# A change to a kernel

A Trainium2 kernel in raw Bass. Each change is traced through the code before it is run; then its result is given, and at the end why.

## The inputs

From the reference program:

~~~python
kernel_name = 'mk_gnn_preln_d1_gnn_r8_e717e5'
_drawn_inputs = setup_inputs
def setup_inputs(seed: int=0):
    np.random.seed(seed)
    _w = jnp.asarray
    def _rec_inputs():
        import jax
        import jax.numpy as jnp
        _gk = jax.random.key(seed)
        x = -0.0003713 + 1 * jax.random.normal(jax.random.fold_in(_gk, 1), (6250, 128), jnp.float32)
        _s = jax.random.randint(jax.random.fold_in(_gk, 2), (100000,), 0, 6250, jnp.int32)
        _d = jax.random.randint(jax.random.fold_in(_gk, 3), (100000,), 0, 6250, jnp.int32)
        _loop = jnp.arange(6250, dtype=jnp.int32)
        src = jnp.concatenate([_s, _d, _loop])
        dst = jnp.concatenate([_d, _s, _loop])
        _o = jnp.argsort(dst, stable=True)
        src = src[_o]
        dst = dst[_o]
        edge_attr_64 = 0.000155561 + 1.00019 * jax.random.normal(jax.random.fold_in(_gk, 11), (206250, 64), jnp.float32)
        return (x, src, dst, edge_attr_64)
    x, src, dst, edge_attr_64 = _rec_inputs()
    def _L0_gnn_setup():
        import jax, jax.numpy as jnp
        import numpy as np
        N, E, D, ED = (12500, 75000, 128, 64)
        RMS_EPS = 1.1920929e-07
        DEG_POWER = 0.5
        key = jax.random.key(seed)
        ks = jax.random.split(key, 12)
        s = 0.05
        return {'x': jax.random.normal(ks[0], (N, D), jnp.float32), 'edge_index': jax.random.randint(ks[1], (2, E), 0, N, jnp.int32), 'edge_attr': jax.random.normal(ks[2], (E, ED), jnp.float32), 'W1n': jax.random.normal(ks[3], (D, D), jnp.float32) * s, 'b1n': jnp.zeros((D,), jnp.float32), 'W2n': jax.random.normal(ks[4], (D, D), jnp.float32) * s, 'b2n': jnp.zeros((D,), jnp.float32), 'W1e': jax.random.normal(ks[5], (ED, D), jnp.float32) * s, 'b1e': jnp.zeros((D,), jnp.float32), 'W2e': jax.random.normal(ks[6], (D, D), jnp.float32) * s, 'b2e': jnp.zeros((D,), jnp.float32), 'gin_eps': jnp.float32(0.0), 'rms_w': jnp.ones((D,), jnp.float32)}
    _L0_gnn_all = _L0_gnn_setup()
    _L0_gnn_in = {k: v for k, v in _L0_gnn_all.items() if k in ('W1n', 'b1n', 'W2n', 'b2n', 'W1e', 'b1e', 'W2e', 'b2e', 'gin_eps', 'rms_w')}
    del _L0_gnn_all
    return {'x': x, 'src': src, 'dst': dst, 'edge_attr_64': edge_attr_64, 'L0_gnn_W1n': _L0_gnn_in['W1n'], 'L0_gnn_b1n': _L0_gnn_in['b1n'], 'L0_gnn_W2n': _L0_gnn_in['W2n'], 'L0_gnn_b2n': _L0_gnn_in['b2n'], 'L0_gnn_W1e': _L0_gnn_in['W1e'], 'L0_gnn_b1e': _L0_gnn_in['b1e'], 'L0_gnn_W2e': _L0_gnn_in['W2e'], 'L0_gnn_b2e': _L0_gnn_in['b2e'], 'L0_gnn_gin_eps': _L0_gnn_in['gin_eps'], 'L0_gnn_rms_w': _L0_gnn_in['rms_w']}
def setup_inputs(seed=0):
    import zlib
    import numpy as np
    out = dict(_drawn_inputs(seed))
    spreads = {'L0_gnn_b1n': (0.0, 1.396),
     'L0_gnn_b2n': (0.0, 0.606),
     'L0_gnn_b1e': (0.0, 2.0),
     'L0_gnn_b2e': (0.0, 2.0),
     'L0_gnn_rms_w': (1.0, 0.2)}
    factors = {'edge_attr_64': 8.0, 'L0_gnn_W1e': 8.0, 'L0_gnn_W2e': 3.995}
    for name, (base, spread) in spreads.items():
        noise = np.random.default_rng([zlib.crc32(name.encode()), seed]).standard_normal(out[name].shape)
        drawn = base * np.exp(spread * noise) if base else spread * noise
        out[name] = jnp.asarray(drawn.astype(out[name].dtype))
    for name, factor in factors.items():
        out[name] = (out[name] * factor).astype(out[name].dtype)
    return out
~~~

## The kernel

This version passes the check below. Parts that the changes do not touch are left out, as marked.

~~~python
import concourse.bass as bass
from concourse import mybir
from contextlib import ExitStack
F32 = mybir.dt.float32
F16 = mybir.dt.float16
BF16 = mybir.dt.bfloat16
I32 = mybir.dt.int32
ALU = mybir.AluOpType
ACT = mybir.ActivationFunctionType
AX = mybir.AxisListType
# ... lines 11 to 18 stand in the diff
U = TS // 4
UNITS_D = [(0, 4), (4, 4), (8, 4), (12, 4), (16, 2)]
UNITS_G = [(0, 2), (2, 4), (6, 4), (10, 4), (14, 4)]
UD, UG = len(UNITS_D), len(UNITS_G)
UL = TD // 2
RL = 3
GROUP_AT = [0, 5, 10, 14]
S = -(-E // (128 * TS))
# ... lines 27 to 34 left out
NPASS = -(-N // W)
# ... lines 36 to 40 left out
ROW = 1 + D
XW = ROW + D
SLICE = 7
J = 2 * S
DIV, SHIFT = 2675, 17
assert all(n * DIV >> SHIFT == n // NBLK and n * DIV < 2 ** 24 for n in range(NB * NBLK))
ACCW = N + 2 * WIN
ROWP = -(-S * TD * 128 // 128)
MASKED = -4096.0
EPS_LN = 1e-5
EPS_RMS = 1.1920929e-07
def build(nc, t):
    ctx = ExitStack()
    with ctx:
        def sb(name, shape, dt=F32):
# ... lines 56 to 62 stand in the diff
        rel_s = sb("rel_s", [128, S, TS])
        rel_d = sb("rel_d", [128, S, TD])
        lo_h = sb("lo_h", [128, S, TD], F16)
        iota_l = sb("iota_l", [128, 128, LB], F16)
        hi_f = sb("hi_f", [128, S, TD])
        code = sb("code", [128, S, TD])
        s_parts = sb("s_parts", [128, LK], F16)
        off = sb("off", [128, 3, S])
        base_f = sb("base_f", [1, 2 * S])
        base_i = sb("base_i", [1, 2 * S], I32)
        npass_i = sb("npass_i", [1, 2], I32)
# ... lines 74 to 90 left out
        iota = sb("iota", [128, WIN])
# ... lines 92 to 100 left out
        nid_f = sb("nid_f", [128, J])
        nid_i = sb("nid_i", [128, 3, J], I32)
        nid_h = sb("nid_h", [128, 3, J], BF16)
# ... lines 104 to 118 left out
        x_sb = take(NBLK, D).rearrange("p (k d) -> p k d", k=NBLK)
        rows = take(NBLK, ROW).rearrange("p (k d) -> p k d", k=NBLK)
# ... lines 121 to 123 left out
        tile_oh = work[:, 0:J * XC // 2].bitcast(BF16).rearrange("p (j w t) -> p j w t", w=W, t=TD)
        low_of = take(128 * J // 2).bitcast(BF16).rearrange("p (n j) -> p n j", j=J)
        high_of = take(NBLK * J // 2).bitcast(BF16).rearrange("p (n j) -> p n j", j=J)
        iota_rep = acc[:, 0:128 * J // 2].bitcast(BF16).rearrange("p (n j) -> p n j", j=J)
# ... lines 128 to 134 left out
        dst_e, heads = temp(S * TS), temp(S * TS)
        src_d, src_row, src_row16 = temp(S * TD), temp(ROWP), temp(ROWP // 2).bitcast(F16)
        rel16 = temp(S * TS // 2).bitcast(F16)
        base_b = temp(2 * S)
        head_off = code[:, :, :].rearrange("p s t -> p (s t)")[:, 0:5 * S]
        def steps_of(ap, per):
            return ap.rearrange("p (s t) -> p s t", t=per)
        def split_sems(names, scope):
# ... lines 143 to 152 stand in the diff
            return [(dense, h[:, :, 0:4].unsqueeze(2).broadcast_to((128, S, 4, 4))),
                    (a[:, :, 16:TD], h[:, :, 0:2]),
                    (a[:, :, TD:TD + 2], h[:, :, TD:TD + 2]),
# ... lines 156 to 166 stand in the diff
            @block.sync
            def _(sp):
                for to, of in [(parts_f[:, 0, 0, :], t["b1e"]), (parts_f[:, 0, 1, :], t["b2n"]),
                               (b2e_b[:, :], t["b2e"].broadcast_to((128, D)))]:
                    sp.dma_start(to, of).then_inc(bias_in, 16)
                sp.dma_start(dst_e.bitcast(I32), t["dst_e"]).then_inc(dst_in, 16)
                sp.dma_start(heads.bitcast(I32), t["heads"].broadcast_to((128, S * TS))).then_inc(heads_in, 16)
                sp.dma_start(head_off.bitcast(I32), t["head_off"]).then_inc(edge_in, 16)
                sp.dma_start(base_b.bitcast(I32), t["base"].broadcast_to((128, 2 * S))).then_inc(edge_in, 16)
                sp.dma_start(src_row.bitcast(I32), t["src_row"]).then_inc(src_in, 16)
                sp.dma_start(src_d.bitcast(I32), t["src_d"]).then_inc(src_in, 16)
                weights = [
                    (w1n[:, :], t["W1n"]), (w1e[0:ED, :], t["W1e"]), (w1e[ED:2 * ED, :], t["W1e"]), (w2e[:, :], t["W2e"]),
                    (w2n[:, :], t["W2n"]), (rmsw_b[:, :], t["rms_w"].broadcast_to((128, D))),
                    (b2e_col[:, :], t["b2e"].rearrange("o d -> d o")), (b1n[:, :], t["b1n"].rearrange("o d -> d o")),
                    (eps1[:, :], t["eps"].broadcast_to((128, 1))),
                ]
                for to, of in weights:
                    sp.dma_start(to, of).then_inc(w_in, 16)
                sp.wait_ge(parts_ready, 1)
                for half in range(2):
                    for b in range(2):
                        for m in range(3):
                            row = half * ED + m
                            sp.dma_start(bias_split[row:row + 1, b, :].rearrange("o (g d) -> o g d", d=D),
                                         parts[:, b, m, :].unsqueeze(1).broadcast_to((1, 4, D))).then_inc(split_in, 16)
                sp.wait_ge(low_src_ready, 1)
# ... lines 194 to 219 stand in the diff
                act.wait_ge(mean_ready, 1)
                for k in range(*halves[1]):
                    ins = nc.scalar.activation(rows[:, k, 1:ROW], x_sb[:, k, :], ACT.Square, bias=stat[:, 1, k:k + 1],
                                               accum_out=stat[:, 2, k:k + 1])
                ins.then_inc(summed_sq, 1)
                def root(out, of, k):
                    act.wait_ge(squared, k)
                    nc.scalar.activation(out, of, ACT.Sqrt).then_inc(root_ready, 1)
                for j, (k0, k1) in enumerate(slices):
                    for h, (h0, h1) in enumerate(halves):
                        if k0 == h0:
                            root(stat[:, 3, h0:h1], stat[:, 2, h0:h1], h + 1)
                            act.wait_ge(scale_ready, h + 1)
                    for k in range(k0, k1):
                        ins = nc.scalar.activation(rows[:, k, 1:ROW], x_sb[:, k, :], ACT.Relu, bias=stat[:, 4, k:k + 1],
                                                   scale=stat[:, 3, k:k + 1])
                    ins.then_inc(normed, 1)
                root(stat[:, 1, :], deg[:, :], 3)
                act.wait_ge(low_src_out, 16)
                for j, (k0, k1) in enumerate(slices):
                    act.wait_ge(scaled, j + 1)
                    nc.scalar.activation(T16[:, k0:k1, 0:D], scaled_rows[:, k0:k1, :], ACT.Copy).then_inc(high_part, 1)
            @block.gpsimd
            def _(pool):
                def numbers(out, pattern, channel=0):
                    nc.gpsimd.iota(out, pattern=pattern, base=0, channel_multiplier=channel,
                                   allow_small_or_imprecise_dtypes=True).then_inc(consts, 1)
                numbers(part_f[:, :], [[0, 1]], 1)
                nc.gpsimd.memset(ones[:, :], 1.0).then_inc(consts, 1)
                numbers(iota[:, :], [[1, WIN]])
                pool.wait_ge(consts, 3)
                nc.gpsimd.affine_select(out=ident[:, :], in_=ones[:, :], compare_op=ALU.is_equal, fill=0.0, base=0,
                                        pattern=[[-1, 128]], channel_multiplier=1).then_inc(consts, 1)
# ... lines 253 to 259 stand in the diff
                    tail = rel[:, S - 1, TD + 2:TS].rearrange("p (i g) -> p i g", g=4)
                    parts_of = [(rel[:, S - 1, TD:TD + 2], left, [[-128 * GROUP_AT[1], 2]]),
                                (tail[:, :, 0:2], left - 128, [[-128, 4], [-128 * GROUP_AT[1], 2]]),
                                (tail[:, :, 2:4], left - 128 * GROUP_AT[2], [[-128, 4], [-128 * 4, 2]])]
                    for part, last, pattern in parts_of:
                        nc.gpsimd.affine_select(out=part, in_=part, compare_op=ALU.is_ge, fill=MASKED, base=last, pattern=pattern,
                                                channel_multiplier=-1).then_inc(masked, 1)
                pool.wait_ge(bias_in, 48)
                for j, (k0, k1) in enumerate(slices):
                    pool.wait_ge(normed, j + 1)
                    nc.gpsimd.tensor_tensor(rows[:, k0:k1, 1:ROW], rows[:, k0:k1, 1:ROW],
                                            b2e_b[:, :].unsqueeze(1).broadcast_to((128, k1 - k0, D)), ALU.add).then_inc(based, 1)
# ... lines 272 to 274 left out
            def _(pe):
                pe.wait_ge(consts, 4)
                pe.wait_ge(found, 1)
                for j in range(5):
                    mm = nc.tensor.matmul(bank[4][:, 0:1], ones_bf[:, :], outside[:, j:j + 1], start=j == 0, stop=j == 4)
                mm.then_inc(total_ready, 1)
                pe.wait_ge(w_in, 16 * 9)
                nc.tensor.matmul(bank[6][:, 0:1], w1n[:, :], b2e_col[:, :], start=True, stop=True).then_inc(b1n_ps, 1)
                def degree_pass(p):
                    pe.wait_ge(oh_ready, p + 1)
                    for j in range(J):
                        mm = nc.tensor.matmul(bank[5][0:XC, j:j + 1], tile_oh[:, j, :, :].rearrange("p w t -> p (w t)"), ones_bf[:, 0:1],
                                              start=True, stop=True)
                    mm.then_inc(counted, 1)
                    pe.wait_ge(spread_ready, p + 1)
                    for j in range(J):
                        mm = nc.tensor.matmul(bank[7][:, 0:NBLK], low_of[0:XC, :, j], high_of[0:XC, :, j], start=False, stop=j == J - 1,
# ... lines 292 to 295 left out
                pe.wait_ge(npass_ready, 1)
                n_pass = pe.value_load(npass_i[0:1, 0:1], min_val=1, max_val=NPASS)
                with pe.Fori(0, n_pass) as p:
                    degree_pass(p)
            @block.vector
            def _(v):
                n, n_roots = [0], [0]
                def step(ins):
# ... lines 304 to 310 stand in the diff
                v.wait_ge(consts, 1)
                pos_i = stat[:, 5, 0:4].bitcast(I32)
                nc.vector.tensor_scalar(stat[:, 5, 4:5], part_f[:, :], 9363.0, None, ALU.mult)
                nc.vector.tensor_copy(pos_i[:, 2:3], part_f[:, :])
                step(nc.vector.tensor_scalar(stat[:, 5, 5:6], part_f[:, :], 3641.0, None, ALU.mult))
                step(nc.vector.tensor_copy(pos_i[:, 0:2], stat[:, 5, 4:6]))
                nc.vector.tensor_scalar(pos_i[:, 2:3], pos_i[:, 2:3], GW - 1, None, ALU.bitwise_and)
# ... lines 318 to 324 left out
                v.wait_ge(bias_in, 48)
# ... lines 326 to 331 left out
                nc.vector.tensor_copy(parts[:, :, 2, :], left_f).then_inc(parts_ready, 1)
                top, bits = stat[:, 5, 8:9], stat[:, 5, 9:10]
                step(nc.vector.tensor_reduce(top, b2e_b[:, :], AX.X, ALU.max, apply_absolute_value=True))
                step(nc.vector.tensor_scalar(top, top, 12.0, None, ALU.add))
                step(nc.vector.tensor_scalar(bits.bitcast(I32), top.bitcast(I32), 0x7F800000, None, ALU.bitwise_and))
                step(nc.vector.tensor_copy(top, bits.bitcast(I32)))
                nc.vector.tensor_scalar(stat[:, 5, 11:12], top, float(14 << 23), None, ALU.subtract)
                step(nc.vector.tensor_scalar(stat[:, 5, 10:11], top, -1.0, float(254 << 23), ALU.mult, ALU.add))
# ... lines 340 to 347 stand in the diff
                for (out, _), (a, h) in zip(by_group(rel_flat, heads), by_group(dst_e, heads)):
                    ins = nc.vector.tensor_tensor(out, a, h, ALU.subtract)
                step(ins)
                nc.vector.tensor_reduce(extreme[:, 1:2], rel_flat, AX.X, ALU.min)
                nc.vector.tensor_reduce(extreme[:, 4:5], rel_flat, AX.X, ALU.max)
                v.wait_ge(edge_in, 32)
                nc.vector.tensor_copy(base_b, base_b.bitcast(I32))
                step(nc.vector.tensor_copy(head_off, head_off.bitcast(I32)))
                off_v = head_off[:, 0:3 * S].rearrange("p (a s) -> p a s", a=3)
                base_v = base_b.rearrange("p (s a) -> p a s", a=2)
                nc.vector.tensor_tensor(off[:, 0:2, :], off_v[:, 0:2, :], base_v[:, 0:1, :].broadcast_to((128, 2, S)), ALU.subtract)
                step(nc.vector.tensor_tensor(off[:, 2, :], off_v[:, 2, :], base_v[:, 1, :], ALU.subtract))
                flat_o = off[:, :, :].rearrange("p a s -> p (a s)")
                nc.vector.tensor_reduce(extreme[:, 2:3], flat_o, AX.X, ALU.min)
                step(nc.vector.tensor_reduce(extreme[:, 3:4], flat_o, AX.X, ALU.max))
                for j, (limit, op) in enumerate(((W / 2, ALU.is_gt), (0.0, ALU.is_lt), (0.0, ALU.is_lt),
                                                 (float(WIN - GW + 1), ALU.is_ge), (float(GW), ALU.is_ge))):
# ... lines 365 to 371 stand in the diff
                def scales(k0, k1):
                    part = slice(k0, k1)
                    mean_e, var_e, mean_o, var_o = [bn[:, part, i] for i in (1, 2, 4, 5)]
                    a, root, b, var = [stat[:, i, part] for i in (0, 3, 4, 2)]
                    nc.vector.tensor_tensor(b, mean_e, mean_o, ALU.add)
                    step(nc.vector.tensor_tensor(a, mean_e, mean_o, ALU.subtract))
                    step(nc.vector.tensor_tensor(a, a, a, ALU.mult))
# ... lines 379 to 381 left out
                def offsets(k0, k1):
                    part = slice(k0, k1)
                    a, root, b, var = [stat[:, i, part] for i in (0, 3, 4, 2)]
                    inverse_root(root, var, a)
                    if k0 == 0:
# ... lines 387 to 389 left out
                    ins.then_inc(scale_ready, 1)
# ... lines 391 to 400 left out
                late = slice(*halves[1])
                v.wait_ge(summed_x, 1)
                nc.vector.tensor_scalar(stat[:, 1, late], stat[:, 0, late], -1.0 / D, None, ALU.mult).then_inc(mean_ready, 1)
                v.wait_ge(total_ready, 1)
                step(nc.vector.tensor_scalar(fast[:, :], bank[4][:, 0:1], 0.0, None, ALU.is_equal))
                nc.vector.tensor_scalar(heads, heads, fast[:, 0:1], None, ALU.mult)
                step(nc.vector.tensor_scalar(npass_f[:, :], fast[:, :], float(1 - NPASS), float(NPASS), ALU.mult, ALU.add))
                for (out, _), (a, h) in zip(by_group(rel_flat, heads), by_group(dst_e, heads)):
# ... lines 409 to 412 left out
                nc.vector.tensor_tensor(dst_e, dst_e, heads, ALU.subtract).then_inc(rel_ready, 1)
                scales(*halves[0])
                v.wait_ge(rel_ready, 1)
                nc.vector.tensor_copy(rel_d[:, :, :], steps_of(dst_e, TS)[:, :, 0:TD]).then_inc(npass_ready, 1)
# ... lines 417 to 420 left out
                v.wait_ge(masked, 6)
                def degree_pass(p):
# ... lines 423 to 427 left out
                    pass_step(nc.vector.tensor_copy(rel16, dst_e))
                    rel_t = rel16.rearrange("p (j t) -> p j t", t=TD)
                    for w in range(W):
                        ins = nc.vector.tensor_scalar(tile_oh[:, :, w, :], rel_t, float(w), None, ALU.is_equal)
                    ins.then_inc(oh_ready, 1)
                    pass_step(nc.vector.tensor_scalar(nid_i[:, 0, :], nid_f[:, :], float(DIV), None, ALU.mult))
                    pass_step(nc.vector.tensor_scalar(nid_i[:, 1, :], nid_i[:, 0, :], SHIFT, None, ALU.arith_shift_right))
# ... lines 435 to 441 stand in the diff
                    nc.vector.tensor_tensor(low_of, nid_h[:, 0, :].unsqueeze(1).broadcast_to((128, 128, J)), iota_rep, ALU.is_equal)
                    v.wait_ge(counted, p + 1)
                    pass_step(nc.vector.tensor_copy(nid_h[0:XC, 2, :], bank[5][0:XC, 0:J]))
                    nc.vector.tensor_tensor(high_of[0:XC, :, :], high_of[0:XC, :, :],
                                            nid_h[0:XC, 2, :].unsqueeze(1).broadcast_to((XC, NBLK, J)), ALU.mult).then_inc(spread_ready, 1)
                    nc.vector.tensor_scalar(dst_e, dst_e, float(-W), None, ALU.add)
# ... lines 448 to 457 left out
                step(nc.vector.tensor_scalar(iota_s[:, :], iota[:, 0:GW], float(W), penalty[:, 0:1], ALU.is_ge, ALU.mult))
                nc.vector.tensor_tensor(iota_s[:, :], iota_s[:, :], iota[:, 0:GW], ALU.add)
                v.wait_ge(src_in, 32)
                flat = [b[:, :, :].rearrange("p s t -> p (s t)") for b in (code, lo_h, hi_f)]
                times_i = flat[0].bitcast(I32)
                row_i, row_f = src_row.bitcast(I32), src_row
                nc.vector.tensor_copy(row_f, row_i)
                step(nc.vector.tensor_copy(src_d, src_d.bitcast(I32)))
# ... lines 466 to 473 left out
                encode(nc, code, hi_f, rel_d, steps_of(heads[:, 0:S * TD], TD), step)
# ... lines 475 to 477 left out
                nc.vector.tensor_copy(rows[:, :, 0], stat[:, 1, :]).then_inc(s_written, 1)
                nc.vector.tensor_scalar(stat[:, 2, :], stat[:, 1, :], SCALE_S, None, ALU.mult).then_inc(deg_done, 1)
                step(nc.vector.tensor_scalar(stat[:, 0, :], stat[:, 1, :], x_scale[:, 0:1], None, ALU.mult))
                for j, (k0, k1) in enumerate(slices):
                    v.wait_ge(based, j + 1)
                    nc.vector.tensor_tensor(scaled_rows[:, k0:k1, :], rows[:, k0:k1, 1:ROW],
                                            stat[:, 0, k0:k1].unsqueeze(2).broadcast_to((128, k1 - k0, D)),
# ... lines 485 to 487 left out
                v.wait_ge(b1n_ps, 1)
# ... lines 489 to 491 left out
                for j, (k0, k1) in enumerate(slices):
                    v.wait_ge(high_part, j + 1)
                    nc.vector.tensor_tensor(T16[:, k0:k1, D:2 * D], scaled_rows[:, k0:k1, :], T16[:, k0:k1, 0:D], ALU.subtract)
                v.wait_ge(split_in, 16 * 12)
# ... lines 496 to 510 left out
        loop.idx = take(2, TG).bitcast(I32).rearrange("p (u t) -> p u t", u=2)
# ... lines 512 to 518 left out
        with nc.Fori(0, n_pass) as _:
            edge_pass(nc, t, loop, table, low_src, T16, acc, rel_s, rel_d, lo_h, iota_l, hi_f, code, s_parts, off, base_f, base_i,
                      x_scale, w1e, w2e, bias_split, ones_bf, iota, iota_s, iota_c, iota_h, part_f, bank, bank2)
        with ExitStack() as st:
            (staged, turned, scaled, combined, combT_ps, combT_ready, hidden_ps, hidden_ready, mlp_ps, out_ready,
             squared, ms_ready, rms_ready, inverse, normed, y_ready, stored, rows_in, rest_in, x_in) = split_sems(
                "staged turned scaled_sums combined combT_ps combT_ready hidden_ps hidden_ready mlp_ps out_ready "
                "squared ms_ready rms_ready inverse normed_out y_ready stored_out rows_in rest_in x_back", st)
            block = st.enter_context(nc.Block())
            G = 4
            GROUPS = -(-NBLK // G)
            def pair():
                return take(2, G, NB).rearrange("p (u g n) -> p u g n", u=2, g=G)
            o[0] = epilogue_from
            stage, comb, combT, hidT, squares = pair(), pair(), pair(), pair(), pair()
            turned_b, combT_b, hidden_b, mlp_b = [[bank[2 * i + u][:, :].rearrange("p (g n) -> p g n", g=G) for u in range(2)]
                                                  for i in range(4)]
            norm = sb("norm", [128, 3, 2, G])
            def blocks(e):
                return NBLK - e * G if isinstance(e, int) and e == GROUPS - 1 else G
            def cols(e):
                return bass.ds(e * G, blocks(e))
            def live(e):
                return not isinstance(e, int) or 0 <= e < GROUPS
            LAG = 3
            LOOP = (2, (GROUPS - 2) // 2)
            def chunks(eng, one, between=None):
                for s in range(2 * LOOP[0]):
                    one(s, s % 2)
                if between:
                    between()
                with eng.Fori(*LOOP) as i:
                    for u in range(2):
                        one(2 * i + u, u)
                for s in range(2 * LOOP[1], GROUPS + LAG):
                    one(s, s % 2)
            @block.scalar
            def _(act):
                def to_stage(e, u):
                    n = blocks(e)
                    nc.scalar.activation(stage[:, u, 0:n, :], acc[:, 0:NB * NBLK].rearrange("f (p k) -> f k p", k=NBLK)[:, cols(e), :],
                                         ACT.Copy).then_inc(staged, 1)
                def one(s, u):
                    if live(s - 2):
                        e = s - 2
                        act.wait_ge(out_ready, e + 1)
                        for g in range(blocks(e)):
                            blk = bass.ds(e * G + g, 1)
                            ins = nc.scalar.activation(squares[:, u, g, :], rows[:, blk, 1:ROW].rearrange("p o d -> p (o d)"),
# ... lines 568 to 574 left out
                    if live(s):
                        n = blocks(s)
                        act.wait_ge(combT_ps, s + 1)
                        nc.scalar.activation(combT[:, u, 0:n, :], combT_b[u][:, 0:n, :], ACT.Copy).then_inc(combT_ready, 1)
                    if live(s + 1):
                        to_stage(s + 1, 1 - u)
                    if live(s - 2):
# ... lines 582 to 588 stand in the diff
                    if live(s):
                        pe.wait_ge(staged, s + 1)
                        for g in range(blocks(s)):
                            mm = nc.tensor.transpose(turned_b[u][:, g, :], stage[:, u, g, :], ident[:, :])
                        mm.then_inc(turned, 1)
                    if live(s - 1):
                        m = blocks(s - 1)
# ... lines 596 to 611 left out
                chunks(pe, one)
            @block.vector
            def _(v):
                def one(s, u):
                    if live(s - 2):
                        m = blocks(s - 2)
                        v.wait_ge(mlp_ps, s - 1)
                        nc.vector.tensor_tensor(rows[:, cols(s - 2), 1:ROW], mlp_b[u][:, 0:m, :], rows[:, cols(s - 2), 1:ROW],
                                                ALU.add).then_inc(out_ready, 1)
                    if live(s):
                        n = blocks(s)
                        v.wait_ge(turned, s + 1)
                        nc.vector.tensor_tensor(comb[:, u, 0:n, :], turned_b[u][:, 0:n, :],
                                                rows[:, cols(s), 0:1].broadcast_to((128, n, D)), ALU.mult).then_inc(scaled, 1)
                        v.wait_ge(scaled, s + 1)
                        nc.vector.scalar_tensor_tensor(out=comb[:, u, 0:n, :], in0=rows[:, cols(s), 1:ROW], scalar=eps1[:, 0:1],
# ... lines 628 to 632 left out
                    if live(s - LAG):
                        e = s - LAG
                        v.wait_ge(rms_ready, e + 1)
                        nc.vector.reciprocal(norm[:, 2, 1 - u, 0:blocks(e)], norm[:, 1, 1 - u, 0:blocks(e)]).then_inc(inverse, 1)
                        v.wait_ge(inverse, e + 1)
                        for g in range(blocks(e)):
                            blk = bass.ds(e * G + g, 1)
                            out = rows[:, blk, 1:ROW].rearrange("p o d -> p (o d)")
# ... lines 641 to 651 stand in the diff
                                            ALU.add).then_inc(y_ready, 1)
                with pool.Fori(0, GROUPS - 1) as e:
                    one(e)
                one(GROUPS - 1)
            @block.sync
# ... lines 657 to 677 stand in the diff
    nc.all_engine_barrier()
    for s in sems:
        nc.sync.sem_clear(s)
    nc.all_engine_barrier()
def fetched(c, i):
    first, n = UNITS_G[i]
    return [j for j in range(first, first + n) if (c * TS + TILE_G[j]) * 128 < E]
# ... lines 685 to 688 left out
def steps(eng, one):
    for c in range(-1, S + 2):
        one(c, c % 2)
def encode(nc, code, hi_f, rel_d, inside, step):
    nc.vector.tensor_scalar(inside, rel_d[:, :, :], 0.0, None, ALU.is_ge)
    step(nc.vector.scalar_tensor_tensor(out=code[:, :, :], in0=hi_f[:, :, :], scalar=float(W), in1=rel_d[:, :, :],
                                        op0=ALU.mult, op1=ALU.add))
    step(nc.vector.scalar_tensor_tensor(out=inside, in0=rel_d[:, :, :], scalar=float(W), in1=inside, op0=ALU.is_lt, op1=ALU.mult))
    step(nc.vector.scalar_tensor_tensor(out=code[:, :, :], in0=code[:, :, :], scalar=1.0, in1=inside, op0=ALU.add, op1=ALU.mult))
    step(nc.vector.tensor_scalar(code[:, :, :], code[:, :, :], -1.0, None, ALU.add))
def column(c):
    return c if isinstance(c, int) else bass.ds(c, 1)
def edge_pass(nc, t, loop, table, low_src, T16, acc, rel_s, rel_d, lo_h, iota_l, hi_f, code, s_parts, off, base_f, base_i,
              x_scale, w1e, w2e, bias_split, ones_bf, iota, iota_s, iota_c, iota_h, part_f, bank, bank2):
# ... lines 703 to 706 left out
    with ExitStack() as st:
# ... lines 708 to 746 left out
        with nc.Block() as block:
            @block.sync
            def _(sp):
                def one(c, u):
                    if not live(c):
                        return
                    here = slice(c, c + 1) if isinstance(c, int) else bass.ds(c, 1)
# ... lines 754 to 756 left out
                    sp.dma_start(low_b[:, u, :], low_src[here, :].broadcast_to((128, TD * 128))).then_inc(low_in[u], 16)
# ... lines 758 to 766 left out
                steps(sp, one)
            @block.gpsimd
            def _(pool):
                def one(c, u):
# ... lines 771 to 773 left out
                    for i in range(UG):
# ... lines 775 to 777 left out
                        for j in fetched(c, i):
                            nc.gpsimd.indirect_dma_start(
                                out=edge_rows[:, u, j, 0:ROW], out_offset=None, in_=table,
                                in_offset=bass.IndirectOffsetOnAxis(ap=idx[:, u, j:j + 1], axis=0)).then_inc(gathered[u][i], 16)
                steps(pool, one)
# ... lines 783 to 787 left out
            def _(pe):
                def edge_mlp(c, u, k):
# ... lines 790 to 793 left out
                    for odd in range(2):
                        rowsof = slice(odd * ED, odd * ED + ED)
                        nc.tensor.matmul(z_bank[:, odd * 512:odd * 512 + 2 * D], ones_bf[rowsof, :],
                                         bias_split[rowsof, 0, 0:2 * D], start=True, stop=False)
                    for j in range(2):
                        for odd in range(2):
                            rowsof = slice(odd * ED, odd * ED + ED)
# ... lines 801 to 868 left out
                def one(c, u):
# ... lines 870 to 889 left out
                steps(pe, one)
            @block.scalar
            def _(act):
                def relu(c, u, k):
# ... lines 894 to 901 left out
                    if k >= UD - 1:
# ... lines 903 to 905 left out
                        mine.append((edge_rows[:, u, first:first + n, ROW:XW], z[:, :, 2 - n // 2:2, :]))
# ... lines 907 to 909 left out
                def keep_counts(c, u, p):
# ... lines 911 to 913 left out
                    nc.scalar.activation(
                        strip[:, u, :, 2 * p * W:2 * p * W + 2 * W].rearrange("p k (t w) -> p t k w", t=2),
                        pair_bank[:, :].rearrange("p (t n) -> p t n", t=2)[:, :, 0:CW].rearrange("p t (k w) -> p t k w", w=W),
                        ACT.Copy).then_inc(strip_ready, 1)
                def one(c, u):
                    if live(c - 1):
# ... lines 920 to 922 left out
                        nc.scalar.activation(sum_d, sum_d_ps, ACT.Copy).then_inc(sum_d_ready, 1)
                    for k in range(U):
                        if live(c - 1) and k == 5:
# ... lines 926 to 928 left out
                            nc.scalar.activation(sum_g, sum_g_ps, ACT.Copy).then_inc(sum_g_ready, 1)
                        if live(c - 1) and k == 7:
# ... lines 931 to 933 left out
                            nc.scalar.activation(turned, turned_bank, ACT.Copy).then_inc(turned_ready, 1)
# ... lines 935 to 938 left out
                steps(act, one)
            @block.vector
            def _(v):
# ... lines 942 to 948 left out
                def pair(c, u, p):
                    if not (isinstance(c, int) and c * NA + p < 2):
                        v.wait_ge(pair_ps, c * NA + (p - 1))
                    if 2 * p % LB == 0:
# ... lines 953 to 955 left out
                        nc.vector.tensor_tensor(low_oh[:, (u + 2 * p // LB) % 2, :, :], here.unsqueeze(1).broadcast_to((128, 128, LB)),
# ... lines 957 to 961 left out
                def equal(to, c, first, n):
# ... lines 963 to 965 left out
                    return nc.vector.tensor_tensor(to, here.unsqueeze(2).broadcast_to((128, n, GW)),
                                                   iota_s[:, :].unsqueeze(1).broadcast_to((128, n, GW)), ALU.is_equal)
                def pick_s(c, u, k):
                    v.wait_ge(looked, c * UL + (k + 1))
                    for j in range(2):
                        at_slot = slice(2 * k + j, 2 * k + j + 1)
# ... lines 972 to 980 left out
                def scale_dense(c, u, j):
                    first, n = UNITS_D[j]
                    here = slice(first, first + n)
                    v.wait_ge(s_ready, c * UL + UL)
                    v.wait_ge(equal_d, c * UD + (j + 1))
                    nc.vector.tensor_tensor(sel_d[:, here, :], sel_d[:, here, :], s_d[:, u, here].unsqueeze(2).broadcast_to((128, n, GW)),
# ... lines 987 to 992 left out
                def scale_gathered(c, u, i):
                    first, n = UNITS_G[i]
                    here = slice(first, first + n)
                    v.wait_ge(gathered[u][i], landings(c, u, i))
                    v.wait_ge(equal_g, c * UG + (i + 1))
                    nc.vector.tensor_tensor(sel_g[:, here, :], sel_g[:, here, :], edge_rows[:, u, here, 0:1].broadcast_to((128, n, GW)),
                                            ALU.mult).then_inc(sel_g_ready, 1)
                def at(c, which):
                    return v.value_load(base_i[0:1, 2 * c + which:2 * c + which + 1] if isinstance(c, int)
                                        else base_i[0:1, bass.ds(2 * c + which, 1)], min_val=0, max_val=N + W)
                def add_windows(c):
# ... lines 1004 to 1007 left out
                    nc.vector.tensor_tensor(acc[:, bass.ds(base_g, WIN)], acc[:, bass.ds(base_g, WIN)], win_g, ALU.add).then_inc(added, 1)
                    v.wait_ge(added, c * 2 + 1)
                    nc.vector.tensor_tensor(acc[:, bass.ds(base_d, WIN)], acc[:, bass.ds(base_d, WIN)], win_d, ALU.add).then_inc(added, 1)
                def keep_x(c):
# ... lines 1012 to 1014 left out
                    nc.vector.tensor_scalar(place[:, 0, :], iota[:, :], off[:, 0, column(c)].unsqueeze(1) if isinstance(c, int)
# ... lines 1016 to 1018 left out
                def places(c):
                    if not (isinstance(c, int) and c < 1):
                        v.wait_ge(win_g_ps, c)
                    for a, scale in ((1, 1.0 / SCALE_S), (2, 1.0)):
                        nc.vector.tensor_scalar(place[:, a, :], iota[:, :], off[:, a, column(c)].unsqueeze(1) if isinstance(c, int)
                                                else off[:, a, column(c)], scale, ALU.is_equal, ALU.mult).then_inc(place_ready, 1)
                def one(c, u):
# ... lines 1026 to 1060 left out
                steps(v, one)
                n = [0]
                def step(ins):
                    n[0] += 1
                    ins.then_inc(codes_ready, 1)
                    v.wait_ge(codes_ready, n[0])
# ... lines 1067 to 1069 left out
                nc.vector.tensor_copy(base_i[:, :], base_f[:, :])
                encode(nc, code, hi_f, rel_d, loop.scratch, step)
        clear(nc, every)
def kernel(**inputs):
    import numpy as _np
    import concourse.bacc as _bacc
    from concourse import mybir as _mybir
# ... lines 1077 to 1089 stand in the diff
    attr = _np.pad(_np.ascontiguousarray(inputs["edge_attr_64"]), ((0, EP - E), (0, 0))).reshape(S, TS, 128, ED)
    heads = dst[:, :, 0]
    dense = src[:, tile_of_slot[:TD], :]
    laid["dst_e"] = dst[:, tile_of_slot, :].transpose(2, 0, 1).reshape(128, S * TS)
    laid["heads"] = heads[:, tile_of_slot].reshape(1, S * TS)
    laid["src_d"] = dense.transpose(2, 0, 1).reshape(128, S * TD)
    laid["src_row"] = dense.reshape(128, ROWP)
    laid["src_g"] = src[:, tile_of_slot[TD:], :].transpose(0, 2, 1)
    laid["attr"] = attr[:, tile_of_slot].reshape(S, TS // 2, 2, 128, ED).transpose(0, 2, 4, 1, 3).reshape(S, 128, TS // 2, 128)
    of_x = heads[:, tile_of_slot[_np.minimum(_np.arange(128) // W, TD - 1)]]
    of_d = heads[:, _np.array(GROUP_AT)[_np.arange(128) // GW]]
    of_g = heads[:, TD + _np.array(GROUP_AT)[_np.arange(128) // GW]]
    of_n = heads[:, tile_of_slot.reshape(2, TD)[:, _np.arange(128) % TD]].reshape(2 * S, 128)
    laid["head_off"] = _np.concatenate([of_x, of_d, of_g, of_n]).T
    laid["base"] = heads[:, [0, TD]].reshape(1, 2 * S)
    arrays, t = {}, {}
    for name, a in laid.items():
        a = _np.ascontiguousarray(a)
        arrays[f"in_{name}"] = a
        t[name] = nc.dram_tensor(f"in_{name}", a.shape, _mybir.dt.from_np(a.dtype), kind="ExternalInput").ap()
    t["out"] = nc.dram_tensor("out", (N, D), F32, kind="ExternalOutput").ap()
# ... lines 1111 to 1113 left out
~~~

## The check

Each version is built for the chip and then run in the instruction-level simulator with its race detector on. The run must end, and the outputs must be finite and agree with the reference within bounds. A version can fail by a data race, a semaphore race, a deadlock, NaN or inf, wrong values, a read of memory that it has not written, or a refusal by the build. The simulator fills memory that was never written with NaN and refuses most reads of bytes that still belong to an earlier tile.

## Change 1, to the kernel above

~~~diff
--- before.py
+++ after.py
@@ -11,8 +11,9 @@
 N, E, D, ED = 6250, 206250, 128, 64
 NB = 128
 NBLK = -(-N // NB)
-PFULL = N // NBLK
-PREST = N - PFULL * NBLK
+NP = 128 * NBLK
+OUT_PARTS = [(0, 112), (112, N // NBLK)]
+PREST = N - N // NBLK * NBLK
 WIN = 128
 TD, TG = 18, 18
 TS = TD + TG
@@ -56,7 +57,7 @@
             return ctx.enter_context(nc.sbuf_tensor(name, shape, dt))
         def sem(name, scope=ctx):
             return scope.enter_context(nc.semaphore(name))
-        table = nc.dram_tensor("node_rows", (N, ROW), F32).ap()
+        table = nc.dram_tensor("node_rows", (NP, ROW), F32).ap()
         low_src = nc.dram_tensor("low_src", (S, TD * 128), F16).ap()
         acc = sb("acc", [128, ACCW])
         t_words = sb("t_words", [128, NBLK * D])
@@ -143,10 +144,8 @@
             return [sem(n, scope) for n in names.split()]
         slices = [(k, min(k + SLICE, NBLK)) for k in range(0, NBLK, SLICE)]
         halves = [(0, 4 * SLICE), (4 * SLICE, NBLK)]
-        def per_node(ap, k0, k1):
-            k2 = min(k1, PREST)
-            body = ap[0:PFULL * NBLK, :].rearrange("(p k) d -> p k d", k=NBLK)[:, k0:k1, :]
-            return body, ap[PFULL * NBLK + k0:PFULL * NBLK + k2, :].unsqueeze(0) if k0 < k2 else None
+        def per_node(ap, p0=0, p1=128):
+            return ap[p0 * NBLK:p1 * NBLK, :].rearrange("(p k) d -> p k d", k=NBLK)
         def by_group(a, of_heads):
             a, h = steps_of(a, TS), steps_of(of_heads, TS)
             dense, rest = a[:, :, 0:16].rearrange("p s (i g) -> p s i g", g=4), a[:, :, TD + 2:TS].rearrange("p s (i g) -> p s i g", g=4)
@@ -156,11 +155,11 @@
                     (rest[:, :, :, 0:2], h[:, :, TD:TD + 2].unsqueeze(2).broadcast_to((128, S, 4, 2))),
                     (rest[:, :, :, 2:4], h[:, :, TD + 4:TD + 6].unsqueeze(2).broadcast_to((128, S, 4, 2)))]
         with ExitStack() as st:
-            (dst_in, edge_in, src_in, w_in, bias_in, split_in, consts, dve, x_padded, scale_ready, normed, based, found, total_ready,
-             heads_in, heads_ready, npass_ready, masked, rel_ready, b1n_ps, parts_ready, oh_ready, counted, spread_ready,
+            (dst_in, edge_in, src_in, w_in, bias_in, split_in, consts, dve, scale_ready, normed, based, found, total_ready,
+             heads_in, repeated, npass_ready, masked, rel_ready, b1n_ps, parts_ready, oh_ready, counted, spread_ready,
              placed, deg_step, deg_done, zeros_ready, squared, root_ready, summed_x, mean_ready, summed_sq, low_src_ready, low_src_out, s_written, stored, scaled, high_part) = split_sems(
-                "dst_in edge_in src_in w_in bias_in split_in consts dve_step x_padded scale_ready normed based found total_ready "
-                "heads_in heads_ready npass_ready masked rel_ready b1n_ps parts_ready oh_ready counted spread_ready "
+                "dst_in edge_in src_in w_in bias_in split_in consts dve_step scale_ready normed based found total_ready "
+                "heads_in repeated npass_ready masked rel_ready b1n_ps parts_ready oh_ready counted spread_ready "
                 "placed deg_step deg_done zeros_ready squared root_ready summed_x mean_ready summed_sq low_src_ready low_src_out s_written stored_rows scaled_part high_part", st)
             x_in = [sem(f"x_in{j}", st) for j in range(len(slices))]
             block = st.enter_context(nc.Block())
@@ -194,26 +193,20 @@
                 sp.dma_start(low_src.rearrange("s e -> (s e)").rearrange("(p r) -> p r", p=128), src_row16).then_inc(low_src_out, 16)
                 sp.wait_ge(s_written, 1)
                 sp.wait_ge(based, len(slices))
-                body, rest = per_node(table, 0, NBLK)
-                sp.dma_start(body, rows[0:PFULL, :, :]).then_inc(stored, 16)
-                sp.dma_start(rest, rows[PFULL:PFULL + 1, 0:PREST, :]).then_inc(stored, 16)
+                sp.dma_start(per_node(table), rows[:, :, :]).then_inc(stored, 16)
                 sp.wait_ge(split_in, 16 * 12)
                 sp.wait_ge(low_src_out, 16)
                 sp.wait_ge(w_in, 16 * len(weights))
-                sp.wait_ge(stored, 32)
+                sp.wait_ge(stored, 16)
             @block.scalar
             def _(act):
-                act.wait_ge(x_padded, 1)
                 for j, (k0, k1) in enumerate(slices):
-                    body, rest = per_node(t["x"], k0, k1)
-                    act.dma_start(x_sb[0:PFULL, k0:k1, :], body).then_inc(x_in[j], 16)
-                    if rest is not None:
-                        act.dma_start(x_sb[PFULL:PFULL + 1, k0:min(k1, PREST), :], rest).then_inc(x_in[j], 16)
-                act.wait_ge(heads_in, 16)
-                nc.scalar.activation(heads, heads.bitcast(I32), ACT.Copy).then_inc(heads_ready, 1)
+                    act.dma_start(x_sb[:, k0:k1, :], per_node(t["x"])[:, k0:k1, :]).then_inc(x_in[j], 16)
+                act.wait_ge(consts, 4)
+                nc.scalar.activation(iota_rep, iota[:, :].unsqueeze(2).broadcast_to((128, 128, J)), ACT.Copy).then_inc(repeated, 1)
                 for j, (k0, k1) in enumerate(slices):
                     if k0 >= halves[1][0]:
-                        act.wait_ge(x_in[j], 32 if k0 < PREST else 16)
+                        act.wait_ge(x_in[j], 16)
                         for k in range(k0, k1):
                             ins = nc.scalar.activation(rows[:, k, 1:ROW], x_sb[:, k, :], ACT.Copy, accum_out=stat[:, 0, k:k + 1])
                 ins.then_inc(summed_x, 1)
@@ -253,7 +246,6 @@
                 numbers(iota_h[:, :], [[0, 2], [1, NBLK]])
                 numbers(iota_c[:, :], [[1, CW]])
                 numbers(iota_l[:, :, :], [[1, 128], [0, LB]])
-                numbers(iota_rep, [[1, 128], [0, J]])
                 pool.wait_ge(rel_ready, 1)
                 left = E - 1 - 128 * ((S - 1) * TS + TD)
                 for rel in (steps_of(dst_e, TS), rel_s):
@@ -304,7 +296,6 @@
                     n[0] += 1
                     ins.then_inc(dve, 1)
                     v.wait_ge(dve, n[0])
-                nc.vector.memset(x_sb[96:128, PREST:NBLK, :], 0.0).then_inc(x_padded, 1)
                 nc.vector.memset(ones_bf[:, :], 1.0)
                 nc.vector.memset(outside[:, :], 0.0)
                 nc.vector.memset(zeros_bf[:, :], 0.0).then_inc(zeros_ready, 1)
@@ -340,8 +331,9 @@
                 step(nc.vector.tensor_scalar(stat[:, 5, 10:11], stat[:, 5, 10:11], float(14 << 23), None, ALU.add))
                 nc.vector.tensor_copy(x_scale[:, :].bitcast(I32), stat[:, 5, 10:12])
                 v.wait_ge(dst_in, 16)
-                step(nc.vector.tensor_copy(dst_e, dst_e.bitcast(I32)))
-                v.wait_ge(heads_ready, 1)
+                nc.vector.tensor_copy(dst_e, dst_e.bitcast(I32))
+                v.wait_ge(heads_in, 16)
+                step(nc.vector.tensor_copy(heads, heads.bitcast(I32)))
                 step(nc.vector.scalar_tensor_tensor(out=rel16, in0=dst_e, scalar=-(W - 1) / 2, in1=heads, op0=ALU.add, op1=ALU.subtract))
                 nc.vector.tensor_reduce(extreme[:, 0:1], rel16, AX.X, ALU.max, apply_absolute_value=True)
                 rel_flat = rel_s[:, :, :].rearrange("p s t -> p (s t)")
@@ -365,7 +357,7 @@
                     ins = nc.vector.tensor_scalar(outside[:, j:j + 1], extreme[:, j:j + 1], limit, None, op)
                 ins.then_inc(found, 1)
                 def statistics(j):
-                    v.wait_ge(x_in[j], 32 if slices[j][0] < PREST else 16)
+                    v.wait_ge(x_in[j], 16)
                     for k in range(*slices[j]):
                         ins = nc.vector.bn_stats(bn[:, k, :], x_sb[:, k, :])
                     step(ins)
@@ -435,7 +427,8 @@
                     pass_step(nc.vector.tensor_copy(nid_h[:, 0, :], nid_i[:, 1, :]))
                     pass_step(nc.vector.scalar_tensor_tensor(out=nid_h[:, 1, :], in0=nid_h[:, 0, :], scalar=-float(NBLK), in1=nid_f[:, :],
                                                              op0=ALU.mult, op1=ALU.add))
-                    v.wait_ge(consts, 8)
+                    v.wait_ge(consts, 7)
+                    v.wait_ge(repeated, 1)
                     v.wait_ge(placed, p + 1)
                     nc.vector.tensor_tensor(high_of, nid_h[:, 1, :].unsqueeze(1).broadcast_to((128, NBLK, J)), iota_rep[:, 0:NBLK, :],
                                             ALU.is_equal)
@@ -582,7 +575,7 @@
                         act.wait_ge(ms_ready, s - 1)
                         nc.scalar.activation(norm[:, 1, u, 0:blocks(s - 2)], norm[:, 1, u, 0:blocks(s - 2)], ACT.Sqrt).then_inc(rms_ready, 1)
                 to_stage(0, 0)
-                chunks(act, one, lambda: act.wait_ge(rest_in, 32))
+                chunks(act, one, lambda: act.wait_ge(rest_in, 16))
             @block.tensor
             def _(pe):
                 def one(s, u):
@@ -641,11 +634,11 @@
                             ins = nc.vector.scalar_tensor_tensor(out=out, in0=out, scalar=norm[:, 2, 1 - u, g:g + 1], in1=rmsw_b[:, :],
                                                                  op0=ALU.mult, op1=ALU.mult)
                         ins.then_inc(normed, 1)
-                v.wait_ge(rows_in, 32)
-                chunks(v, one, lambda: v.wait_ge(rest_in, 32))
+                v.wait_ge(rows_in, 16)
+                chunks(v, one, lambda: v.wait_ge(rest_in, 16))
             @block.gpsimd
             def _(pool):
-                pool.wait_ge(x_in, 32)
+                pool.wait_ge(x_in, 16)
                 def one(e):
                     pool.wait_ge(normed, e + 1)
                     nc.gpsimd.tensor_tensor(x_sb[:, cols(e), :], x_sb[:, cols(e), :], rows[:, cols(e), 1:ROW],
@@ -657,21 +650,20 @@
             def _(sp):
                 near = 2 * LOOP[0] * G
                 for k0, k1, loaded in ((0, near, rows_in), (near, NBLK, rest_in)):
-                    body, rest = per_node(table, k0, k1)
-                    sp.dma_start(rows[0:PFULL, k0:k1, :], body).then_inc(loaded, 16)
-                    sp.dma_start(rows[PFULL:PFULL + 1, k0:min(k1, PREST), :], rest).then_inc(loaded, 16)
-                body, rest = per_node(t["x"], 0, NBLK)
-                sp.dma_start(x_sb[0:PFULL, :, :], body).then_inc(x_in, 16)
-                sp.dma_start(x_sb[PFULL:PFULL + 1, 0:PREST, :], rest).then_inc(x_in, 16)
-                body, rest = per_node(t["out"], 0, NBLK)
+                    sp.dma_start(rows[:, k0:k1, :], per_node(table)[:, k0:k1, :]).then_inc(loaded, 16)
+                sp.dma_start(x_sb[:, :, :], per_node(t["x"])).then_inc(x_in, 16)
+                def store(cols):
+                    for p0, p1 in OUT_PARTS:
+                        sp.dma_start(per_node(t["out"], p0, p1)[:, cols, :], x_sb[p0:p1, cols, :]).then_inc(stored, 16)
                 with sp.Fori(0, GROUPS - 1) as e:
                     sp.wait_ge(y_ready, e + 1)
-                    sp.dma_start(body[:, bass.ds(e * G, G), :], x_sb[0:PFULL, bass.ds(e * G, G), :]).then_inc(stored, 16)
-                sp.dma_start(rest, x_sb[PFULL:PFULL + 1, 0:PREST, :]).then_inc(stored, 16)
+                    store(bass.ds(e * G, G))
+                p = OUT_PARTS[-1][1]
+                sp.dma_start(t["out"][p * NBLK:N, :].unsqueeze(0), x_sb[p:p + 1, 0:PREST, :]).then_inc(stored, 16)
                 sp.wait_ge(y_ready, GROUPS)
                 last = (GROUPS - 1) * G
-                sp.dma_start(body[:, last:NBLK, :], x_sb[0:PFULL, last:NBLK, :]).then_inc(stored, 16)
-                sp.wait_ge(stored, 16 * (GROUPS + 1))
+                store(slice(last, NBLK))
+                sp.wait_ge(stored, 16 * (2 * GROUPS + 1))
 class LoopBuffers:
     pass
 def clear(nc, sems):
@@ -1077,13 +1069,13 @@
     from concourse.bass_utils import run_bass_kernel_spmd as _run
     nc = _bacc.Bacc("TRN2", target_bir_lowering=False, num_devices=1)
     layout = {
-        "x": ("x", (N, D)),
         "W1n": ("L0_gnn_W1n", (D, D)), "b1n": ("L0_gnn_b1n", (1, D)), "W2n": ("L0_gnn_W2n", (D, D)),
         "b2n": ("L0_gnn_b2n", (1, D)), "W1e": ("L0_gnn_W1e", (ED, D)), "b1e": ("L0_gnn_b1e", (1, D)),
         "W2e": ("L0_gnn_W2e", (D, D)), "b2e": ("L0_gnn_b2e", (1, D)), "eps": ("L0_gnn_gin_eps", (1, 1)),
         "rms_w": ("L0_gnn_rms_w", (1, D)),
     }
     laid = {name: _np.ascontiguousarray(inputs[given]).reshape(shape) for name, (given, shape) in layout.items()}
+    laid["x"] = _np.pad(_np.ascontiguousarray(inputs["x"]), ((0, NP - N), (0, 0)))
     tile_of_slot = _np.array(TILE_D + TILE_G)
     src = _np.pad(_np.ascontiguousarray(inputs["src"]), (0, EP - E), mode="edge").reshape(S, TS, 128)
     dst = _np.pad(_np.ascontiguousarray(inputs["dst"]), (0, EP - E), mode="edge").reshape(S, TS, 128)
~~~

### Trace

1. The diff in order:
   - Constants: `PFULL` goes, and `NP` and `OUT_PARTS` come.
   - `table` grows from `N` to `NP` rows, and `per_node` returns one view.
   - Semaphores: `x_padded` and `heads_ready` go, and `repeated` comes.
   - The store of `rows` becomes one DMA, with `stored` awaited at 16.
   - ACT loads `x_sb` whole, no longer converts `heads`, and writes `iota_rep`.
   - Pool loses the `iota_rep` iota, and DVE loses the `x_sb` memset.
   - DVE converts `heads`, and `statistics` waits for 16.
   - The degree pass waits `consts` 7 and `repeated` 1.
   - Epilogue: the waits `rows_in`, `rest_in` and `x_in` become 16, the loads are whole, and the stores are split in two.
   - Host: `x` is padded to `NP` rows.

2. Shapes. NBLK = ceil(6250/128) = 49, NP = 6272, N // NBLK = 127, and PREST = 6250 - 6223 = 27. `per_node(table)` and `per_node(t["x"])` take rows 0:6272 and give [128, 49, d]. Host `x` is padded by 22 rows to 6272, and `t["x"]` is declared from that array, so the view is in bounds. `layout` loses "x", and `laid["x"]` is set before the loop that declares tensors.

3. Semaphore names. Both the tuple and the string drop `x_padded` after `dve` / `dve_step` and put `repeated` after `heads_in`, so positions stay matched.

4. Prologue loads. Each `x_in[j]` now gets exactly one DMA of 16, and both readers, `statistics` and the ACT sum loop, wait for 16. Does the lost memset leave anything unwritten? It covered partitions 96:128, columns 27:49. The DMA now writes all 128 partitions of every slice, and the pads arrive as host zeros, which are the same values. The removed `act.wait_ge(x_padded, 1)` ordered only that memset against the DMA, and the memset is gone.

5. `iota_rep`. J = 2S, S = ceil(206250/4608) = 45, J = 90. The view covers 128*45 = 5760 words of `acc`, which has 6506. The source is `iota`, [128, 128] F32, written by Pool as the third `consts` increment. Pool waits for `consts` 3 before issuing the fourth, so ACT's wait for 4 implies that `iota` has landed. The broadcast input is [128, 128, 90] and the output bf16 0..127, exact. 11520 free elements is below the 64K the Trainium skill (ScalarE: Activation LUTs) gives for SBUF.

6. Counting `consts` without the removed iota: part_f 1, ones 2, iota 3, ident 4, iota_h 5, iota_c 6, iota_l 7. The degree pass waits for 7, the new total, so it can be met. The printed waits elsewhere are 1, 3 and 4. The readers of `iota_rep` (`high_of`, `low_of`) now follow `v.wait_ge(repeated, 1)`, incremented by the ACT instruction itself. In later trips of the Fori the value stays 1 and the wait passes. Could ACT be stuck before it? It issues seven DMAs and waits only for Pool's `consts` 4, and Pool has no earlier wait but its own 3. No cycle arises.

7. `heads`. DVE now waits `heads_in` 16 (one DMA, one increment of 16) and copies int32 to F32 over the same bytes. The Trainium skill (VectorE: DVE Perf Modes) warns about partial overlap and about same-engine read-after-write. Here the overlap is exact, and `step` waits for the copy. The preceding `dst_e` copy lost its own `step`; does the next reader see it? It is an earlier instruction on the same in-order queue, followed by another DVE op whose completion is awaited, so `rel16` reads after both. ACT no longer touches `heads`.

8. Table store. All 128 partitions of `rows` go out after `s_written` 1 and `based` equal to the slice count. Does partition 127, columns 27:49, hold written data? The Relu, the add of `b2e_b` and the copy into `rows[:, :, 0]` all run over 128 partitions, so yes. One DMA gives `stored` 16, and the wait is 16.

9. Are those pad values finite? Pad nodes have degree 0, and the lines that turn the root into `stat[:, 1, :]` are left out. The printed lines bear on it: `scaled_rows` multiplies every partition's rows by `stat[:, 0, :]`, and `T16` holds the result, minus its own rounding, for all partitions. An infinite scale would put NaN into partition 127 of `T16` already in the passing version, where the one-hot lookups contract over partitions. So the scale is finite there, and this change leaves it alone. The LayerNorm of a zero row gives a finite value as before, since those zeros were already there. The stored pads are therefore finite, and gathers index real nodes only.

10. Epilogue loads. near = 2*2*4 = 16, and `rows[:, 0:16]` raises `rows_in` to 16. DVE in s = 0..3 reads columns 0:16 only; then comes `rest_in` 16 for 16:49, awaited by DVE and ACT before the loop. `x_in` here is a single semaphore with one DMA, and Pool waits for 16. Every count has exactly one producer. Partition 127's pads, not loaded before, now come from the table and the padded `x`.

11. Output. GROUPS = 13, and the Fori runs e = 0..11.
   - e = 0 waits `y_ready` 1 and stores columns 0:4 for partitions 0:112 (rows 0:5488) and 112:127 (rows 5488:6223).
   - e = 5 stores 20:24 after `y_ready` 6.
   - e = 11 stores 44:48 after 12.
   - The single-row store takes `out[6223:6250]` from `x_sb[127:128, 0:27]`, columns already covered by `y_ready` 12.
   - Then `y_ready` 13 and column 48 in two parts.

   Transfers: 24 + 1 + 2 = 27, and the wait is 16*(2*13+1) = 16*27. Regions are disjoint and cover 6250 rows: 127*49 + 27 = 6250. DMA may start at partition 112.

12. Space: no new SBUF buffer appears; only the DRAM table grows. No printed line left standing names `PFULL`, `heads_ready` or `x_padded`.

13. Weighing. No fault is found on any printed line. The riskiest new access is the DVE read of `iota_rep`, now made by ACT, and `v.wait_ge(repeated, 1)` closes it. Next come the stored pad rows, closed by the full-partition writes and by the finiteness argument of step 9. What remains is the unseen degree guard and any unseen wait for `consts` 8. The forecast is a pass.

Verdict before the run: it passes the check (chance of passing: 90 in 100).

### Result

The version passed the check.

## Why change 1 passed

A near version deadlocked:

~~~text
DeadlockException: Deadlock detected!
simulate(): machine quiescent with 7 timeline(s) still parked — deadlock:
  The program has branches, so an instruction said to be still to come may never run.
  Core 0: ACT is stuck at I-26148 (RegisterMove, just after kernel.py:575): rest_in (Sem206) is 16 and must be >= 32. Everything found on this core that adds to it has run; SP I-26819 (DMACopy, kernel.py:652) is the last in program order.
[cut]
~~~

From that version to this one (the hunks that bear on the fault; 5 others are left out):

~~~diff
--- before.py
+++ after.py
@@ -575,5 +576,5 @@
                         nc.scalar.activation(norm[:, 1, u, 0:blocks(s - 2)], norm[:, 1, u, 0:blocks(s - 2)], ACT.Sqrt).then_inc(rms_ready, 1)
                 to_stage(0, 0)
-                chunks(act, one, lambda: act.wait_ge(rest_in, 32))
+                chunks(act, one, lambda: act.wait_ge(rest_in, 16))
             @block.tensor
             def _(pe):
~~~

The easiest place to break is the recount of semaphores after each split load became one DMA. Before the change a load sent a body and a remainder, each with `.then_inc(loaded, 16)`, so `rest_in` reached 32. Now `sp.dma_start(rows[:, k0:k1, :], per_node(table)[:, k0:k1, :]).then_inc(loaded, 16)` runs once for `rest_in`, so 16 is the final value. Two engines wait on it: DVE through `v.wait_ge(rest_in, 16)` and ACT through `chunks(act, one, lambda: act.wait_ge(rest_in, 16))`.

The near version kept `act.wait_ge(rest_in, 32)` in ACT. Its message names exactly this: ACT is stuck, `rest_in` "is 16 and must be >= 32", and everything that adds to it has run, the last being SP I-26819. The differing line lowers that wait to 16.

The rule comes from the code's counts and the message: a wait above the sum of all increments is never met. The Trainium skill (DMA: Bandwidth & Descriptors) adds that only the full 16 means one DMA has landed, so 16 is also not too low. The epilogue's other recounted waits agree: `rows_in` 16, `x_in` 16, and `stored` 16 * 27 for 24 + 1 + 2 output transfers.

On a chip. No chip run of this version is shown, and a pass in the simulator leaves that open.

The trace in hindsight. The forecast was right. Step 10 decided it: it matched `rest_in` 16 to one DMA and named both waiters, DVE and ACT. One slip stands in step 12: not only the DRAM table grows, since the DRAM input `x` also grows to `NP` rows, as step 2 says; the verdict does not rest on it. Recounted: NBLK 49, NP 6272, PREST 27, S 45, J 90, GROUPS 13, 27 output transfers. Step 9 rested on left-out lines for the degree root and the lookups, and on the passing version for finiteness; the pass settles that no NaN reached the outputs in this run. It also settles step 13's doubt about an unseen wait, since the run ended.

To carry over. When two DMAs that increment one semaphore are merged into one, recount the total and lower every wait on that semaphore that counted the lost increment, on every engine, including a wait passed as a lambda into a shared loop helper.
